# Four residual graph layers with typed-edge attention and split-precision matmuls

A Trainium2 kernel in raw Bass, and a series of changes to it. Each change is traced through the code, then its result is given.

The sync engine streams 34 weight chunks through the six slots of `raw`. Chunks 0, 1, 2 and 22 (`WHOLE`) are multiplied in fp32 directly. For each other chunk the scalar engine writes the leading part to a slot of the five-slot ring `w_hi` and raises `hi_done`, and the vector engine writes the remainder to `w_lo` and raises `lo_done`, two counts per chunk on each. The tensor engine awaits `lo_done`, multiplies, and raises `chunk_used`, which lets the scalar engine reuse a ring slot; the sync engine refills a `raw` slot after `lo_done`, or after `chunk_used` for a whole chunk. Around this pipeline the engines normalize `x`, build the edge matrices, compute the attention and add the residuals, ordered by named semaphores from `ev(...)`.

## The inputs

The reference program's inputs, by name, type and shape:

~~~text
x: float32 [96, 1024]
src: int32 [1536]
dst: int32 [1536]
edge_type_5: int32 [1536]
edge_weight: float32 [1536]
L0_gnn_edge_type_weights: float32 [4]
L0_gnn_wq: float32 [1024, 1024]
L0_gnn_bq: float32 [1024]
L0_gnn_wk: float32 [1024, 1024]
L0_gnn_bk: float32 [1024]
L0_gnn_wv: float32 [1024, 1024]
L0_gnn_bv: float32 [1024]
L0_gnn_wiq: float32 [1024, 1024]
L0_gnn_biq: float32 [1024]
L0_gnn_wik: float32 [1024, 1024]
L0_gnn_bik: float32 [1024]
L0_gnn_wiv: float32 [1024, 1024]
L0_gnn_biv: float32 [1024]
L0_gnn_wo: float32 [1024, 1024]
L0_gnn_bo: float32 [1024]
L1_gnn_bias: float32 [1024]
L2_gnn_W: float32 [1024, 1024]
L2_gnn_b: float32 [1024]
L3_gnn_W1: float32 [1024, 256]
L3_gnn_b1: float32 [256]
L3_gnn_W2: float32 [256, 1024]
L3_gnn_b2: float32 [1024]
~~~

## The kernel

This version passes the check below.

~~~python
from contextlib import ExitStack
import concourse.bass as bass
from concourse import mybir
N = 96
D = 1024
H = 16
DH = D // H
MID = 256
E = 1536
P = 128
KT = D // P
EC = E // P
HALF = 512
ETYPES = 4
EPS = 1e-5
SCALE = DH ** -0.5
NEG = 1.0e30
TPC = 2
CW = TPC * D
LAYERS = ["q", "k", "v", "iq", "ik", "iv", "o", "W"]
CPL = KT // TPC
C_W1 = len(LAYERS) * CPL
C_W2 = C_W1 + 1
NCHUNK = C_W2 + 1
WHOLE = {0, 1, 2, 22}
SPLIT = [c for c in range(NCHUNK) if c not in WHOLE]
RAW_RING = 6
SPLIT_RING = 5
WARM_UP = 12
KEEP_BUSY = (8, 9, 9)
def gnn_kernel(nc, x, weights, bias_t, bias_rows, b1_row, edge_cols, edge_w, edge_rows, type_w, out):
    f32, f32r, bf16, i32 = (mybir.dt.float32, mybir.dt.float32r, mybir.dt.bfloat16, mybir.dt.int32)
    ALU = mybir.AluOpType
    ACT = mybir.ActivationFunctionType
    AX = mybir.AxisListType
    ctx = ExitStack()
    with ctx:
        def sb(name, shape, dt=f32):
            return ctx.enter_context(nc.sbuf_tensor(name, shape, dt))
        def sem(name):
            return ctx.enter_context(nc.semaphore(name))
        raw = sb("raw", [P, RAW_RING, CW])
        w_hi = sb("w_hi", [P, SPLIT_RING, CW], f32r)
        w_lo = sb("w_lo", [P, SPLIT_RING, CW], f32r)
        set_a, set_b, set_c = ((sb(f"{n}_hi", [P, KT, N], f32r), sb(f"{n}_lo", [P, KT, N], f32r))
                               for n in ("set_a", "set_b", "set_c"))
        parts_of = {"h": set_a, "v": set_a, "ag": set_a, "q": set_b, "attn": set_b, "ah3": set_b,
                    "k": set_c, "ah2": set_c}
        h_t = sb("h_t", [P, KT, N])
        z_t = sb("z_t", [P, KT, N])
        xa = sb("xa", [N, D])
        xb = sb("xb", [N, D])
        u = sb("u", [N, D])
        y_sb = sb("y_sb", [N, D])
        arena = sb("arena", [P, 4096])
        onehot = arena[:, :].bitcast(bf16)
        dst_oh = onehot[:, 0:2304].rearrange("p (c a n) -> p c a n", c=EC, a=2)
        src_oh = onehot[:, 2304:6912].rearrange("p (c a n) -> p c a n", c=EC, a=4)
        probs = arena[0:N, 0:1536].rearrange("p (h m) -> p h m", h=H)
        q2t = arena[:, 1536:2304].rearrange("p (k n) -> p k n", k=KT)
        k2t = arena[:, 2304:3072].rearrange("p (k n) -> p k n", k=KT)
        probs_t = arena[0:N, 1536:3072].rearrange("p (h m) -> p h m", h=H)
        v2 = arena[0:N, 3072:4096]
        b_l2 = arena[0:N, 0:D]
        b2_tile = arena[0:N, 3072:4096]
        bt = sb("bt", [P, 6, KT])
        b1 = sb("b1", [1, MID])
        ecol_i = sb("ecol_i", [P, 3, EC], i32)
        ecol = sb("ecol", [P, 3, EC])
        ew = sb("ew", [P, EC])
        ew_parts = sb("ew_parts", [P, 3, EC], bf16)
        ew_rest = sb("ew_rest", [P, 2, EC])
        erow_i = sb("erow_i", [2, E], i32)
        erow = y_sb[0:2, :].bitcast(bf16)[:, 0:E]
        coef = sb("coef", [2, P], bf16)
        cell = sb("cell", [P, EC])
        later = sb("later", [P, P], bf16)
        junk = z_t[:].rearrange("p k n -> p (k n)").bitcast(bf16)
        n_later = sb("n_later", [P, EC])
        digit = sb("digit", [P, EC])
        tw = sb("tw", [P, ETYPES])
        spa = sb("spa", [P, ETYPES])
        spb = sb("spb", [P, ETYPES])
        sp = sb("sp", [P, ETYPES])
        code = sb("code", [P, EC])
        vtmp = sb("vtmp", [P, EC])
        vtmp2 = sb("vtmp2", [P, EC])
        iota_i = sb("iota_i", [P, N], i32)
        iota = sb("iota", [P, N])
        ident = sb("ident", [P, P])
        ones = sb("ones", [P, N])
        eps_t = sb("eps_t", [P, 1])
        table = sb("table", [P, 1])
        stats = sb("stats", [N, 4, 4, 6])
        mv = sb("mv", [N, 4, 2])
        std = sb("std", [N, 4])
        rstd = sb("rstd", [N, 4])
        cnt = sb("cnt", [N, 2, N])
        deg = sb("deg", [N, 2])
        dsq = sb("dsq", [N, 2])
        dinv = sb("dinv", [N, 2])
        half_a = sb("half_a", [N, 2, N])
        a2t = sb("a2t", [N, N])
        a3t = sb("a3t", [N, N])
        a_s = sb("a_s", [N, N])
        a2_sum = sb("a2_sum", [N, 1])
        w96t = sb("w96t", [N, N])
        mask = sb("mask", [N, N])
        cls = sb("cls", [N, N])
        cls_i = sb("cls_i", [N, N], i32)
        mtmp = sb("mtmp", [N, N])
        nmx = sb("nmx", [N, H])
        sm = sb("sm", [N, H])
        rs = sb("rs", [N, H])
        u1t = sb("u1t", [N, N])
        hid = y_sb[:, 0:MID]
        ps = ctx.enter_context(nc.psum_tensor("ps", [P, 8, HALF], f32))
        def place(h):
            return 4 * (2 * (h // 8) + h % 2) + h % 8 // 2
        def y_ps(i):
            return ps[0:N, 2 * i:2 * i + 2, :]
        PARTS = [(0, MID, MID + HALF), (1, MID + HALF, D), (2, 0, MID)]
        SL = [slice(a, b) for _, a, b in PARTS]
        def part_ps(i):
            bank, a, b = PARTS[i]
            return ps[0:N, bank, 0:b - a]
        raw_in = [sem(f"raw_in{i}") for i in range(RAW_RING)]
        hi_done = sem("hi_done")
        lo_done = sem("lo_done")
        chunk_used = sem("chunk_used")
        consts = sem("consts")
        S = {}
        def ev(name):
            if name not in S:
                S[name] = sem(name)
            return S[name]
        y_slot = {"q": 0, "k": 1, "v": 0, "iq": 1, "ik": 0, "iv": 1}
        block = ctx.enter_context(nc.Block())
        def raw_slot(c):
            return c % RAW_RING
        def wait_raw(eng, c):
            eng.wait_ge(raw_in[raw_slot(c)], 16 * (c // RAW_RING + 1))
        def split_index(c):
            return SPLIT.index(c)
        def columns(tile):
            return slice(0, CW) if tile is None else slice(tile * D, (tile + 1) * D)
        tr_order = ["q", "k", "v", "iq", "ik"]
        bias_of = {"q": 0, "k": 1, "v": 2, "iq": 3, "ik": 4}
        NCONST = 5 + EC
        @block.sync
        def _(sp_):
            sp_.dma_start(xa[:], x).then_inc(ev("x_in"), 16)
            for c in range(NCHUNK):
                old = c - RAW_RING
                if old >= 0:
                    if old in WHOLE:
                        sp_.wait_ge(chunk_used, old + 1)
                    else:
                        sp_.wait_ge(lo_done, TPC * (split_index(old) + 1))
                sp_.dma_start(raw[:, raw_slot(c), :], weights[c]).then_inc(raw_in[raw_slot(c)], 16)
                if c == 23:
                    sp_.wait_ge(ev("tr_h"), 2)
                    sp_.dma_start(u[:], bias_rows[0:1, :].partition_broadcast(N)).then_inc(ev("bo_in"), 16)
                if c == 27:
                    sp_.wait_ge(ev("tr_ik"), 2)
                    sp_.dma_start(y_sb[:], bias_rows[1:2, :].partition_broadcast(N)).then_inc(ev("l1b_in"), 16)
                if c == 29:
                    sp_.wait_ge(ev("probs_tr"), 4)
                    sp_.dma_start(b_l2, bias_rows[2:3, :].partition_broadcast(N)).then_inc(ev("l2b_in"), 16)
                if c == 31:
                    sp_.wait_ge(ev("attn_mm"), 4)
                    sp_.dma_start(b2_tile, bias_rows[3:4, :].partition_broadcast(N)).then_inc(ev("b2_in"), 16)
            sp_.wait_ge(ev("result"), 2)
            sp_.dma_start(out[:, MID:D], xa[:, MID:D]).then_inc(ev("stored0"), 16)
            sp_.wait_ge(ev("stored0"), 16)
        @block.gpsimd
        def _(pool):
            pool.iota(iota_i[:], pattern=[[1, N]], base=0, channel_multiplier=0).then_inc(consts, 1)
            pool.memset(ident[:], 0.0).then_inc(consts, 1)
            pool.memset(later[:], 1.0).then_inc(consts, 1)
            pool.wait_ge(consts, 3)
            pool.affine_select(out=ident[:], in_=ident[:], compare_op=ALU.not_equal, fill=1.0, base=0,
                               pattern=[[-1, P]], channel_multiplier=1).then_inc(consts, 1)
            pool.affine_select(out=later[:], in_=later[:], compare_op=ALU.is_gt, fill=0.0, base=0,
                               pattern=[[1, P]], channel_multiplier=-1).then_inc(consts, 1)
            for c in range(EC):
                pool.memset(digit[:, c:c + 1], 16.0 ** c).then_inc(consts, 1)
            pool.wait_ge(ev("ecol_f"), 1)
            step = ev("code_step")
            steps = [0]
            def chained(ins):
                steps[0] += 1
                ins.then_inc(step, 1)
                pool.wait_ge(step, steps[0])
            for t in range(ETYPES + 1):
                k = (t - 1) % ETYPES
                dst = code if t == 0 else vtmp
                chained(pool.tensor_scalar(dst[:], ecol[:, 2, :], float(t), 2.0 ** k, ALU.is_equal, ALU.mult))
                if t:
                    chained(pool.tensor_tensor(code[:], code[:], vtmp[:], ALU.add))
            pool.wait_ge(consts, NCONST)
            chained(pool.tensor_tensor(code[:], code[:], digit[:], ALU.mult))
            pool.wait_ge(ev("ew_in"), 16)
            chained(pool.tensor_copy(ew_parts[:, 0, :], ew[:]))
            chained(pool.tensor_tensor(ew_rest[:, 0, :], ew[:], ew_parts[:, 0, :], ALU.subtract))
            chained(pool.tensor_copy(ew_parts[:, 1, :], ew_rest[:, 0, :]))
            chained(pool.tensor_tensor(ew_rest[:, 1, :], ew_rest[:, 0, :], ew_parts[:, 1, :], ALU.subtract))
            chained(pool.tensor_copy(ew_parts[:, 2, :], ew_rest[:, 1, :]))
            pool.wait_ge(ev("onehots"), 2)
            for i in range(3):
                pool.tensor_tensor(src_oh[:, :, 1 + i, :], src_oh[:, :, 0, :],
                                   ew_parts[:, i, :].unsqueeze(2).broadcast_to((P, EC, N)),
                                   ALU.mult).then_inc(ev("edge_rows"), 1)
            pool.wait_ge(ev("last"), 1)
            chained(pool.tensor_tensor(code[:], code[:], n_later[:], ALU.mult))
            pool.tensor_tensor(dst_oh[:, :, 1, :], dst_oh[:, :, 0, :],
                               code[:].unsqueeze(2).broadcast_to((P, EC, N)), ALU.mult).then_inc(ev("edge_rows"), 1)
            pool.wait_ge(ev("present"), 1)
            pool.wait_ge(ev("classes"), 1)
            chained(pool.tensor_copy(cls[:], cls_i[:]))
            chained(pool.tensor_scalar(mask[:], mask[:], 1.0, NEG, ALU.subtract, ALU.mult))
            pool.wait_ge(ev("softplus"), 1)
            for j in range(ETYPES):
                k = (j + 1) % ETYPES
                chained(pool.tensor_scalar(mtmp[:], cls[:], float(j), sp[0:N, k:k + 1], ALU.is_equal, ALU.mult))
                last = pool.tensor_tensor(mask[:], mask[:], mtmp[:], ALU.add)
                if j < ETYPES - 1:
                    chained(last)
            last.then_inc(ev("mask"), 1)
            for b in range(4):
                pool.wait_ge(ev("row_sum"), b + 1)
                pool.tensor_tensor(probs[:, 4 * b:4 * b + 4, :], probs[:, 4 * b:4 * b + 4, :],
                                   rs[:, 4 * b:4 * b + 4].unsqueeze(2).broadcast_to((N, 4, N)),
                                   ALU.mult).then_inc(ev("normalized"), 1)
            pool.wait_ge(ev("bo_in"), 16)
            pool.tensor_tensor(xa[:], xa[:], u[:], ALU.add).then_inc(ev("x_bo"), 1)
            pool.wait_ge(ev("l2b_in"), 16)
            pool.wait_ge(ev("a2_sum"), 1)
            pool.tensor_tensor(b_l2, b_l2, a2_sum[:].broadcast_to((N, D)), ALU.mult).then_inc(ev("l2b_rows"), 1)
            pool.wait_ge(ev("l1b_in"), 16)
            for i in range(2):
                pool.wait_ge(ev("stats1"), i + 1)
                pool.tensor_tensor(xa[:, SL[i]], xa[:, SL[i]], y_sb[:, SL[i]], ALU.add).then_inc(ev("x2_part"), 1)
            pool.wait_ge(ev("l2b_rows"), 1)
            pool.wait_ge(ev("x2"), 1)
            pool.tensor_tensor(xb[:], xa[:], b_l2, ALU.add).then_inc(ev("x2_b"), 1)
            pool.wait_ge(ev("b2_in"), 16)
            pool.wait_ge(ev("x3"), 1)
            pool.tensor_tensor(xa[:], xb[:], b2_tile, ALU.add).then_inc(ev("x3_b"), 1)
        @block.scalar
        def _(act):
            act.wait_ge(ev("eps"), 1)
            act.activation(table[:], eps_t[:], ACT.Sqrt).then_inc(ev("tables"), 1)
            act.dma_start(ecol_i[:], edge_cols).then_inc(ev("ecol_in"), 16)
            act.dma_start(erow_i[:], edge_rows).then_inc(ev("row_in"), 16)
            act.dma_start(tw[:], type_w).then_inc(ev("tw_in"), 16)
            act.dma_start(ew[:], edge_w).then_inc(ev("ew_in"), 16)
            def split(c, tile=None):
                if c in WHOLE:
                    return
                i = split_index(c)
                wait_raw(act, c)
                if i >= SPLIT_RING:
                    act.wait_ge(chunk_used, SPLIT[i - SPLIT_RING] + 1)
                s = columns(tile)
                act.activation(w_hi[:, i % SPLIT_RING, s], raw[:, raw_slot(c), s], ACT.Copy)\
                   .then_inc(hi_done, TPC if tile is None else 1)
            def evacuate(name):
                act.wait_ge(chunk_used, CPL * (LAYERS.index(name) + 1))
                i = tr_order.index(name)
                if i:
                    act.wait_ge(ev(f"tr_{tr_order[i - 1]}"), 2)
                for hf in range(2):
                    act.activation(y_sb[:, hf * HALF:(hf + 1) * HALF], y_ps(y_slot[name])[:, hf, :],
                                   ACT.Copy).then_inc(ev(f"y_{name}"), 1)
            def leading(name, src, per):
                for b in range(KT // per):
                    act.wait_ge(ev(f"{name}_t"), b + 1)
                    s = slice(per * b, per * b + per)
                    act.activation(parts_of[name][0][:, s, :], src[:, s, :], ACT.Copy).then_inc(ev(f"{name}_h"), 1)
            def leading_ps(name, tiles, per):
                for b in range(tiles // per):
                    act.wait_ge(ev(f"{name}_mm"), b + 1)
                    act.activation(parts_of[name][0][:, per * b:per * (b + 1), :],
                                   ps[:, 4 + b, 0:per * N].rearrange("p (k n) -> p k n", k=per),
                                   ACT.Copy).then_inc(ev(f"{name}_h"), 1)
            def root(i):
                act.wait_ge(ev(f"mv{i}"), 1)
                act.activation(std[:, i:i + 1], mv[:, i, 1:2], ACT.Sqrt, bias=eps_t[0:N, :]).then_inc(ev(f"std{i}"), 1)
            root(0)
            act.dma_start(bt[:], bias_t).then_inc(ev("bt_in"), 16)
            act.dma_start(b1[:], b1_row).then_inc(ev("b1_in"), 16)
            act.wait_ge(ev("row_in"), 16)
            act.activation(erow, erow_i[:], ACT.Copy).then_inc(ev("erow"), 1)
            act.wait_ge(ev("tr_h"), 2)
            act.wait_ge(ev("h_t"), 1)
            act.activation(h_t[:, 4:8, :], ps[:, 3, 0:4 * N].rearrange("p (k n) -> p k n", k=4),
                           ACT.Copy).then_inc(ev("h_t"), 1)
            leading("h", h_t, 4)
            act.wait_ge(ev("neg_abs"), 1)
            act.activation(spb[:], spa[:], ACT.Exp).then_inc(ev("sp_exp"), 1)
            act.wait_ge(ev("sp_exp"), 1)
            act.activation(sp[:], spb[:], ACT.Ln, bias=1.0).then_inc(ev("sp_ln"), 1)
            for c in range(3, 6):
                for tile in range(TPC):
                    split(c, tile)
            evacuate("q")
            split(6)
            split(7)
            leading("q", z_t, 4)
            split(8)
            split(9)
            evacuate("k")
            split(10)
            split(11)
            leading("k", z_t, 4)
            for c in range(12, 15):
                split(c)
            evacuate("v")
            split(15)
            act.wait_ge(ev("deg"), 2)
            act.activation(dsq[:], deg[:], ACT.Sqrt).then_inc(ev("dsq"), 1)
            act.wait_ge(chunk_used, 3 * CPL)
            leading("v", z_t, 4)
            for c in range(16, 19):
                split(c)
            evacuate("iq")
            for c in range(19, 21):
                split(c)
            split(21)
            evacuate("ik")
            act.wait_ge(ev("tables"), 1)
            act.activation(table[:], eps_t[:], ACT.Exp).then_inc(ev("tables"), 1)
            split(23)
            for b in range(4):
                if b == 2:
                    split(24)
                act.wait_ge(ev("row_max"), b + 1)
                for k in range(4):
                    h = 4 * b + k
                    last = act.activation(probs[:, h, :], probs[:, h, :], ACT.Exp, bias=nmx[:, h:h + 1], scale=-1.0,
                                          accum_out=sm[:, h:h + 1])
                last.then_inc(ev("exps"), 1)
            split(25, 0)
            for b in range(4):
                if b == 2:
                    split(25, 1)
                act.wait_ge(ev("probs_tr"), b + 1)
                act.activation(probs_t[:, 4 * b:4 * b + 4, :], ps[0:N, 4 + b, 0:4 * N].rearrange("p (h m) -> p h m", h=4),
                               ACT.Copy).then_inc(ev("probs_t"), 1)
            split(26, 0)
            leading("attn", z_t, 2)
            split(26, 1)
            split(27)
            split(28)
            act.wait_ge(ev("tables"), 2)
            act.activation(table[:], eps_t[:], ACT.Sqrt).then_inc(ev("tables"), 1)
            split(29)
            split(30)
            root(1)
            split(31)
            root(2)
            leading_ps("ah2", KT, 2)
            split(32)
            split(33)
            root(3)
            leading_ps("ah3", KT, 2)
            act.wait_ge(ev("hid_mm"), 1)
            for k in range(2):
                s = slice(k * P, (k + 1) * P)
                act.activation(hid[:, s], ps[0:N, 3, s], ACT.Relu).then_inc(ev("hid"), 1)
            leading_ps("ag", 2, 1)
            act.wait_ge(ev("result"), 3)
            act.dma_start(out[:, 0:MID], xa[:, 0:MID]).then_inc(ev("stored1"), 16)
            act.wait_ge(ev("stored1"), 16)
        @block.vector
        def _(dve):
            done = sem("dve_chain")
            chain = [0]
            def link(ins):
                chain[0] += 1
                ins.then_inc(done, 1)
                dve.wait_ge(done, chain[0])
            def split(c, tile=None):
                if c in WHOLE:
                    return
                i = split_index(c)
                dve.wait_ge(hi_done, TPC * i + (TPC if tile is None else tile + 1))
                s = columns(tile)
                dve.tensor_tensor(w_lo[:, i % SPLIT_RING, s], raw[:, raw_slot(c), s],
                                  w_hi[:, i % SPLIT_RING, s].bitcast(f32), ALU.subtract)\
                   .then_inc(lo_done, TPC if tile is None else 1)
            def add_bias(name, dst, banks):
                for b in range(2):
                    dve.wait_ge(ev(f"tr_{name}"), b + 1)
                    dve.tensor_tensor(dst[:, 4 * b:4 * b + 4, :],
                                      ps[:, banks[b], 0:4 * N].rearrange("p (k n) -> p k n", k=4),
                                      bt[:, bias_of[name], 4 * b:4 * b + 4].unsqueeze(2).broadcast_to((P, 4, N)),
                                      ALU.add).then_inc(ev(f"{name}_t"), 1)
            def rest(name, src, per, blocks):
                for b in blocks:
                    dve.wait_ge(ev(f"{name}_h"), b + 1)
                    s = slice(per * b, per * b + per)
                    hi, lo = parts_of[name]
                    dve.tensor_tensor(lo[:, s, :], src[:, s, :], hi[:, s, :].bitcast(f32),
                                      ALU.subtract).then_inc(ev(f"{name}_l"), 1)
            def rest_ps(name, tiles, per):
                for b in range(tiles // per):
                    s = slice(per * b, per * (b + 1))
                    hi, lo = parts_of[name]
                    dve.wait_ge(ev(f"{name}_h"), b + 1)
                    dve.tensor_tensor(lo[:, s, :], ps[:, 4 + b, 0:per * N].rearrange("p (k n) -> p k n", k=per),
                                      hi[:, s, :].bitcast(f32), ALU.subtract).then_inc(ev(f"{name}_l"), 1)
            def bn(i, seg, xt):
                return dve.bn_stats(stats[:, i, seg, :], xt)
            def aggregate(i, nseg):
                dve.bn_aggr(mv[:, i, :], stats[:, i, 0:nseg, :]).then_inc(ev(f"mv{i}"), 1)
            def reciprocal_std(i):
                dve.wait_ge(ev(f"std{i}"), 1)
                link(dve.reciprocal(rstd[:, i:i + 1], std[:, i:i + 1]))
            dve.memset(eps_t[:], EPS).then_inc(ev("eps"), 1)
            dve.memset(ones[:], 1.0).then_inc(ev("ones"), 1)
            link(dve.memset(coef[:], 1.0))
            dve.memset(coef[0:1, :], float(N)).then_inc(ev("coef"), 1)
            dve.wait_ge(ev("x_in"), 16)
            link(bn(0, 0, xa[:, 0:HALF]))
            link(bn(0, 1, xa[:, HALF:D]))
            aggregate(0, 2)
            dve.wait_ge(consts, 1)
            link(dve.tensor_copy(iota[:], iota_i[:]))
            dve.wait_ge(ev("mv0"), 1)
            for hf in range(2):
                s = slice(hf * HALF, (hf + 1) * HALF)
                if hf:
                    reciprocal_std(0)
                    dve.wait_ge(consts, 5)
                    dve.tensor_scalar(a_s[:], ident[0:N, 0:N], rstd[:, 0:1], None, ALU.mult).then_inc(ev("scale0"), 1)
                dve.tensor_scalar(u[:, s], xa[:, s], mv[:, 0, 0:1], 0.0, ALU.subtract, ALU.max).then_inc(ev("h0"), 1)
            dve.wait_ge(ev("ecol_in"), 16)
            dve.tensor_copy(ecol[:], ecol_i[:]).then_inc(ev("ecol_f"), 1)
            dve.wait_ge(ev("ecol_f"), 1)
            def one_hots(oh, k):
                dve.tensor_tensor(oh[:, :, 0, :], iota[:].unsqueeze(1).broadcast_to((P, EC, N)),
                                  ecol[:, k, :].unsqueeze(2).broadcast_to((P, EC, N)),
                                  ALU.is_equal).then_inc(ev("onehots"), 1)
            dve.wait_ge(ev("tr_h"), 1)
            dve.tensor_copy(h_t[:, 0:4, :], ps[:, 2, 0:4 * N].rearrange("p (k n) -> p k n", k=4)).then_inc(ev("h_t"), 1)
            one_hots(src_oh, 0)
            one_hots(dst_oh, 1)
            rest("h", h_t, 4, range(2))
            dve.wait_ge(ev("tw_in"), 16)
            link(dve.tensor_scalar(spa[:], tw[:], -1.0, None, ALU.mult))
            dve.tensor_tensor(spa[:], spa[:], tw[:], ALU.min).then_inc(ev("neg_abs"), 1)
            link(dve.tensor_scalar(vtmp2[:], ecol[:, 0, :], float(N), None, ALU.mult))
            link(dve.tensor_tensor(cell[:], vtmp2[:], ecol[:, 1, :], ALU.add))
            dve.wait_ge(ev("cells"), 1)
            dve.wait_ge(consts, NCONST)
            cells_ps = ps[:, 5:8, :].rearrange("p b n -> p (b n)")
            for c in range(EC):
                s = slice(P * c, P * c + P)
                dve.scalar_tensor_tensor(out=junk[:, s], in0=cells_ps[:, s], scalar=cell[:, c:c + 1], in1=later[:],
                                         op0=ALU.is_equal, op1=ALU.mult, accum_out=n_later[:, c:c + 1])\
                   .then_inc(ev("counted"), 1)
                if c == 5:
                    split(2)
            dve.wait_ge(ev("counted"), EC)
            dve.tensor_scalar(n_later[:], n_later[:], 0.0, None, ALU.is_equal).then_inc(ev("last"), 1)
            for c in range(3, 6):
                for tile in range(TPC):
                    split(c, tile)
            split(6)
            dve.wait_ge(ev("bt_in"), 16)
            add_bias("q", z_t, (4, 7))
            split(7)
            rest("q", z_t, 4, range(2))
            split(8)
            split(9)
            split(10)
            dve.wait_ge(ev("graph_mm"), 2)
            dve.tensor_tensor(cnt[:, 0, :], ps[0:N, 5, 0:N], ident[0:N, 0:N], ALU.add).then_inc(ev("cnt0"), 1)
            link(dve.scalar_tensor_tensor(out=cls[:], in0=ident[0:N, 0:N], scalar=0.5, in1=ps[0:N, 5, N:2 * N],
                                          op0=ALU.mult, op1=ALU.max))
            dve.tensor_scalar(mask[:], cls[:], 0.0, None, ALU.is_gt).then_inc(ev("present"), 1)
            dve.tensor_scalar(cls_i[:], cls[:].bitcast(i32), 23, 3, ALU.logical_shift_right, ALU.bitwise_and)\
               .then_inc(ev("classes"), 1)
            dve.tensor_copy(w96t[:], ps[0:N, 6, 0:N]).then_inc(ev("w96t"), 1)
            dve.wait_ge(ev("cnt0"), 1)
            dve.tensor_reduce(deg[:, 0:1], cnt[:, 0, :], AX.X, ALU.add).then_inc(ev("deg"), 1)
            add_bias("k", z_t, (4, 7))
            split(11)
            rest("k", z_t, 4, range(2))
            split(12)
            split(13)
            split(14)
            dve.wait_ge(ev("cnt_tr"), 1)
            link(dve.tensor_copy(cnt[:, 1, :], ps[0:N, 5, 2 * N:3 * N]))
            dve.tensor_reduce(deg[:, 1:2], cnt[:, 1, :], AX.X, ALU.add).then_inc(ev("deg"), 1)
            add_bias("v", z_t, (4, 7))
            split(15)
            rest("v", z_t, 4, range(2))
            dve.wait_ge(ev("dsq"), 1)
            link(dve.reciprocal(dinv[:], dsq[:]))
            for i in range(2):
                dve.tensor_scalar(half_a[:, i, :], cnt[:, i, :], dinv[:, i:i + 1], None,
                                  ALU.mult).then_inc(ev("half_a"), 1)
            dve.wait_ge(ev("sp_ln"), 1)
            link(dve.tensor_scalar(spa[:], tw[:], 0.0, None, ALU.max))
            dve.tensor_tensor(sp[:], sp[:], spa[:], ALU.add).then_inc(ev("softplus"), 1)
            for c in range(16, 19):
                split(c)
            add_bias("iq", q2t, (4, 5))
            split(19)
            dve.wait_ge(ev("half_tr"), 2)
            dve.tensor_scalar(a2t[:], ps[0:N, 7, 0:N], dinv[:, 0:1], None, ALU.mult).then_inc(ev("adjacency"), 1)
            dve.tensor_scalar(a3t[:], ps[0:N, 7, N:2 * N], dinv[:, 1:2], None, ALU.mult).then_inc(ev("adjacency"), 1)
            split(20)
            split(21)
            add_bias("ik", k2t, (6, 7))
            dve.wait_ge(ev("mask"), 1)
            def row_maximum(b):
                s = slice(4 * b, 4 * b + 4)
                dve.wait_ge(ev("scores"), b + 1)
                link(dve.scalar_tensor_tensor(out=probs[:, s, :],
                                              in0=ps[0:N, 4 + b, 0:4 * N].rearrange("p (h m) -> p h m", h=4),
                                              scalar=-SCALE, in1=mask[:].unsqueeze(1).broadcast_to((N, 4, N)),
                                              op0=ALU.mult, op1=ALU.subtract))
                dve.tensor_reduce(nmx[:, s], probs[:, s, :], AX.X, ALU.min).then_inc(ev("row_max"), 1)
            def reciprocal_sum(b):
                s = slice(4 * b, 4 * b + 4)
                dve.wait_ge(ev("exps"), b + 1)
                dve.reciprocal(rs[:, s], sm[:, s]).then_inc(ev("row_sum"), 1)
            row_maximum(0)
            row_maximum(1)
            split(23)
            reciprocal_sum(0)
            reciprocal_sum(1)
            row_maximum(2)
            row_maximum(3)
            split(24)
            reciprocal_sum(2)
            reciprocal_sum(3)
            dve.wait_ge(ev("iv_half"), 1)
            dve.tensor_copy(v2[:, 0:HALF], y_ps(y_slot["iv"])[:, 0, :]).then_inc(ev("v2a"), 1)
            split(25, 0)
            dve.wait_ge(ev("iv_half"), 2)
            dve.tensor_copy(v2[:, HALF:D], y_ps(y_slot["iv"])[:, 1, :]).then_inc(ev("v2b"), 1)
            split(25, 1)
            for b in range(4):
                s = slice(2 * b, 2 * b + 2)
                dve.wait_ge(ev("attn_mm"), b + 1)
                dve.tensor_tensor(z_t[:, s, :], ps[:, 4 + b, 0:2 * N].rearrange("p (k n) -> p k n", k=2),
                                  bt[:, 5, s].unsqueeze(2).broadcast_to((P, 2, N)), ALU.add).then_inc(ev("attn_t"), 1)
                if b:
                    rest("attn", z_t, 2, [b - 1])
            rest("attn", z_t, 2, [3])
            split(26, 0)
            split(26, 1)
            split(27)
            dve.wait_ge(ev("row_mm"), 1)
            dve.tensor_copy(a2_sum[:], ps[0:N, 3, 0:1]).then_inc(ev("a2_sum"), 1)
            split(28)
            dve.wait_ge(ev("x_bo"), 1)
            for i in range(3):
                dve.wait_ge(ev("o_part"), i + 1)
                link(dve.tensor_tensor(xa[:, SL[i]], part_ps(i), xa[:, SL[i]], ALU.add))
                bn(1, i, xa[:, SL[i]]).then_inc(ev("stats1"), 1)
            dve.wait_ge(ev("stats1"), 3)
            aggregate(1, 3)
            dve.wait_ge(ev("mv1"), 1)
            dve.tensor_scalar(u[:, 0:N], xa[:, 0:N], mv[:, 1, 0:1], 0.0, ALU.subtract, ALU.max).then_inc(ev("u1"), 1)
            dve.wait_ge(ev("u1"), 1)
            dve.wait_ge(ev("l1b_in"), 16)
            link(dve.tensor_tensor(xa[:, SL[2]], xa[:, SL[2]], y_sb[:, SL[2]], ALU.add))
            for i in range(2):
                dve.wait_ge(ev("x2_part"), i + 1)
                bn(2, i, xa[:, SL[i]])
                if i == 0:
                    dve.wait_ge(ev("tr_u1"), 1)
                    dve.tensor_copy(u1t[:], ps[0:N, 4, 0:N]).then_inc(ev("u1t"), 1)
            reciprocal_std(1)
            dve.wait_ge(ev("l1_mm"), 1)
            dve.scalar_tensor_tensor(out=xa[:, 0:N], in0=ps[0:N, 5, 0:N], scalar=rstd[:, 1:2], in1=xa[:, 0:N],
                                     op0=ALU.mult, op1=ALU.add).then_inc(ev("x2"), 1)
            dve.wait_ge(ev("x2"), 1)
            link(bn(2, 2, xa[:, SL[2]]))
            def norm_and_scale(i, xt, at, key):
                aggregate(i, 3)
                dve.wait_ge(ev(f"mv{i}"), 1)
                for hf in range(2):
                    s = slice(hf * HALF, (hf + 1) * HALF)
                    if hf:
                        reciprocal_std(i)
                        dve.tensor_scalar(a_s[:], at[:], rstd[:, i:i + 1], None, ALU.mult).then_inc(ev(f"as_{key}"), 1)
                    dve.tensor_scalar(u[:, s], xt[:, s], mv[:, i, 0:1], 0.0, ALU.subtract, ALU.max)\
                       .then_inc(ev(f"u_{key}"), 1)
            norm_and_scale(2, xa[:], a2t, "ah2")
            split(29, 0)
            rest_ps("ah2", KT, 2)
            split(29, 1)
            for c in range(30, 33):
                split(c)
            dve.wait_ge(ev("x2_b"), 1)
            for i in range(3):
                dve.wait_ge(ev("W_part"), i + 1)
                x3 = dve.tensor_tensor(xb[:, SL[i]], part_ps(i), xb[:, SL[i]], ALU.add)
                if i == 2:
                    x3.then_inc(ev("x3"), 1)
                    dve.wait_ge(ev("x3"), 1)
                else:
                    link(x3)
                link(bn(3, i, xb[:, SL[i]]))
            norm_and_scale(3, xb, a3t, "ah3")
            rest_ps("ah3", KT, 2)
            split(33)
            rest_ps("ag", 2, 1)
            dve.wait_ge(ev("x3_b"), 1)
            for i in range(3):
                dve.wait_ge(ev("W2_part"), i + 1)
                dve.tensor_tensor(xa[:, SL[i]], part_ps(i), xa[:, SL[i]], ALU.add).then_inc(ev("result"), 1)
        @block.tensor
        def _(pe):
            def mm(o, l, r, start, stop):
                return pe.matmul(o, l, r, start=start, stop=stop)
            whole_of = {"h": h_t, "v": z_t, "attn": z_t}
            def wait_split(c, tile):
                if c not in WHOLE:
                    pe.wait_ge(lo_done, TPC * split_index(c) + tile + 1)
            def operands(c, z):
                if c in WHOLE:
                    wait_raw(pe, c)
                    return [(whole_of[z], raw[:, raw_slot(c), :].rearrange("p (t n) -> p t n", t=TPC))]
                i = split_index(c)
                hi = w_hi[:, i % SPLIT_RING, :].rearrange("p (t n) -> p t n", t=TPC)
                lo = w_lo[:, i % SPLIT_RING, :].rearrange("p (t n) -> p t n", t=TPC)
                zh, zl = parts_of[z]
                return [(zh, hi), (zh, lo), (zl, hi)]
            def chunk(name, c, z, tiles=range(TPC)):
                pairs = operands(c, z)
                for t in tiles:
                    wait_split(c, t)
                    kt = TPC * (c % CPL) + t
                    for pi, (zp, w) in enumerate(pairs):
                        for hf in range(2):
                            last = mm(y_ps(y_slot[name])[:, hf, :], zp[:, kt, :], w[:, t, hf * HALF:(hf + 1) * HALF],
                                      kt == 0 and pi == 0, kt == KT - 1 and pi == len(pairs) - 1)
                if TPC - 1 in tiles:
                    last.then_inc(chunk_used, 1)
            def last_chunks(chunks, kt0, z, outs, part_done, first=False, between=None,
                            z_ready=None):
                pairs = [operands(c, z) for c in chunks]
                for oi, (acc, a, b) in enumerate(outs):
                    for ci, c in enumerate(chunks):
                        for t in range(TPC):
                            if oi == 0:
                                wait_split(c, t)
                                if z_ready:
                                    pe.wait_ge(z_ready, t + 1)
                            kt = kt0 + TPC * ci + t
                            for pi, (zp, w) in enumerate(pairs[ci]):
                                stop = c == chunks[-1] and t == TPC - 1 and pi == len(pairs[ci]) - 1
                                last = mm(acc, zp[:, kt, :], w[:, t, a:b], first and ci == 0 and t == 0 and pi == 0, stop)
                        if oi == len(outs) - 1 and c != chunks[-1]:
                            last.then_inc(chunk_used, 1)
                    last.then_inc(part_done, 1)
                    if oi == 0 and between:
                        between()
                pe.wait_ge(part_done, len(outs))
                pe.nop().then_inc(chunk_used, 1)
            def transposes(name, banks):
                for b in range(2):
                    pe.wait_ge(ev(f"y_{name}"), b + 1)
                    for k in range(4):
                        kt = 4 * b + k
                        last = pe.transpose(ps[:, banks[b], k * N:(k + 1) * N], y_sb[:, kt * P:(kt + 1) * P],
                                            ident[0:N, 0:N])
                    last.then_inc(ev(f"tr_{name}"), 1)
            def keep_busy(n):
                for _ in range(n):
                    mm(ps[:, 6, 0:P], ident[:], ident[:], True, True)
            pe.wait_ge(consts, 5)
            keep_busy(WARM_UP)
            pe.wait_ge(ev("scale0"), 1)
            for b in range(2):
                pe.wait_ge(ev("h0"), b + 1)
                for k in range(4):
                    kt = 4 * b + k
                    last = mm(ps[:, 2 + b, k * N:(k + 1) * N], u[:, kt * P:(kt + 1) * P], a_s[:], True, True)
                last.then_inc(ev("tr_h"), 1)
            pe.wait_ge(ev("h_t"), 1)
            chunk("q", 0, "h", (0,))
            pe.wait_ge(ev("coef"), 1)
            pe.wait_ge(ev("erow"), 1)
            for b in range(3):
                last = mm(ps[:, 5 + b, :], coef[:], erow[:, b * HALF:(b + 1) * HALF], True, True)
            last.then_inc(ev("cells"), 1)
            chunk("q", 0, "h", (1,))
            pe.wait_ge(ev("h_t"), 2)
            pe.wait_ge(ev("h_l"), 2)
            for c in range(1, 4):
                chunk("q", c, "h")
            chunk("k", 4, "h")
            transposes("q", (4, 7))
            for c in range(5, 8):
                chunk("k", c, "h")
            pe.wait_ge(ev("edge_rows"), 4)
            for c in range(EC):
                last = mm(ps[0:N, 5, 0:2 * N], src_oh[:, c, 0, :], dst_oh[:, c, :, :].rearrange("p a n -> p (a n)"),
                          c == 0, c == EC - 1)
            last.then_inc(ev("graph_mm"), 1)
            for c in range(EC):
                for i in range(3):
                    last = mm(ps[0:N, 6, 0:N], dst_oh[:, c, 0, :], src_oh[:, c, 1 + i, :],
                              c == 0 and i == 0, c == EC - 1 and i == 2)
            last.then_inc(ev("graph_mm"), 1)
            pe.wait_ge(ev("y_q"), 2)
            chunk("v", 8, "h")
            pe.wait_ge(ev("q_t"), 2)
            transposes("k", (4, 7))
            for c in range(9, 12):
                chunk("v", c, "h")
            pe.wait_ge(ev("q_l"), 2)
            pe.wait_ge(ev("y_k"), 2)
            chunk("iq", 12, "q")
            pe.wait_ge(ev("cnt0"), 1)
            pe.transpose(ps[0:N, 5, 2 * N:3 * N], cnt[:, 0, :], ident[0:N, 0:N]).then_inc(ev("cnt_tr"), 1)
            pe.wait_ge(ev("k_t"), 2)
            transposes("v", (4, 7))
            for c in range(13, 16):
                chunk("iq", c, "q")
            pe.wait_ge(ev("k_l"), 2)
            pe.wait_ge(ev("y_v"), 2)
            chunk("ik", 16, "k")
            pe.wait_ge(ev("v_t"), 2)
            pe.wait_ge(ev("deg"), 2)
            transposes("iq", (4, 5))
            chunk("ik", 17, "k")
            pe.wait_ge(ev("half_a"), 2)
            for i in range(2):
                pe.transpose(ps[0:N, 7, i * N:(i + 1) * N], half_a[:, i, :], ident[0:N, 0:N]).then_inc(ev("half_tr"), 1)
            for c in range(18, 20):
                chunk("ik", c, "k")
            pe.wait_ge(ev("v_l"), 2)
            pe.wait_ge(ev("y_iq"), 2)
            chunk("iv", 20, "v", (0,))
            pe.wait_ge(ev("w96t"), 1)
            pe.wait_ge(ev("adjacency"), 2)
            transposes("ik", (6, 7))
            chunk("iv", 20, "v", (1,))
            pe.wait_ge(ev("iq_t"), 2)
            pe.wait_ge(ev("ik_t"), 2)
            for pair in range(2):
                for k in range(4):
                    for odd in range(2):
                        kt = 4 * pair + k
                        r = slice(DH * odd, DH * odd + DH)
                        last = mm(ps[0:N, 4 + 2 * pair + odd, k * N:(k + 1) * N], q2t[r, kt, :], k2t[r, kt, :], True, True)
                        if k == 3:
                            last.then_inc(ev("scores"), 1)
            chunk("iv", 21, "v")
            def transpose_probs(banks):
                for b in banks:
                    pe.wait_ge(ev("normalized"), b + 1)
                    for k in range(4):
                        last = pe.transpose(ps[0:N, 4 + b, k * N:(k + 1) * N], probs[:, 4 * b + k, :], ident[0:N, 0:N])
                    last.then_inc(ev("probs_tr"), 1)
            last_chunks([22, 23], 4, "v", [(y_ps(1)[:, hf, :], hf * HALF, (hf + 1) * HALF) for hf in range(2)],
                        ev("iv_half"), between=lambda: transpose_probs(range(2)))
            transpose_probs(range(2, 4))
            for b in range(4):
                pe.wait_ge(ev("v2b" if b >= 2 else "v2a"), 1)
                pe.wait_ge(ev("probs_t"), 2 * (b // 2) + 2)
                for k in range(4):
                    h = 4 * b + k
                    r = slice(DH * (h % 2), DH * (h % 2) + DH)
                    c0 = (k // 2) * N
                    last = mm(ps[r, 4 + b, c0:c0 + N], v2[:, h * DH:(h + 1) * DH], probs_t[:, place(h), :], True, True)
                last.then_inc(ev("attn_mm"), 1)
            def residual_layer(c0, z, blocks, part_done):
                for ci in range(CPL - 2):
                    pe.wait_ge(blocks, ci + 1)
                    pairs = operands(c0 + ci, z)
                    for t in range(TPC):
                        wait_split(c0 + ci, t)
                        kt = TPC * ci + t
                        for pi, (zp, w) in enumerate(pairs):
                            for i, (_, a, b) in enumerate(PARTS):
                                last = mm(part_ps(i), zp[:, kt, :], w[:, t, a:b], kt == 0 and pi == 0, False)
                    last.then_inc(chunk_used, 1)
                pe.wait_ge(blocks, CPL)
                last_chunks([c0 + 2, c0 + 3], 4, z, [(part_ps(i), a, b) for i, (_, a, b) in enumerate(PARTS)], part_done)
            pe.wait_ge(ev("ones"), 1)
            mm(ps[0:N, 3, 0:1], a2t[:], ones[0:N, 0:1], True, True).then_inc(ev("row_mm"), 1)
            residual_layer(6 * CPL, "attn", ev("attn_l"), ev("o_part"))
            keep_busy(KEEP_BUSY[0])
            pe.wait_ge(ev("u1"), 1)
            pe.transpose(ps[0:N, 4, 0:N], u[:, 0:N], ident[0:N, 0:N]).then_inc(ev("tr_u1"), 1)
            pe.wait_ge(ev("u1t"), 1)
            mm(ps[0:N, 5, 0:N], u1t[:], w96t[:], True, True).then_inc(ev("l1_mm"), 1)
            keep_busy(KEEP_BUSY[1])
            def aggregation(key):
                pe.wait_ge(ev(f"as_{key}"), 1)
                for b in range(4):
                    pe.wait_ge(ev(f"u_{key}"), b // 2 + 1)
                    for k in range(2):
                        kt = 2 * b + k
                        last = mm(ps[:, 4 + b, k * N:(k + 1) * N], u[:, kt * P:(kt + 1) * P], a_s[:], True, True)
                    last.then_inc(ev(f"{key}_mm"), 1)
            aggregation("ah2")
            residual_layer(7 * CPL, "ah2", ev("ah2_l"), ev("W_part"))
            pe.wait_ge(ev("b1_in"), 16)
            mm(ps[0:N, 3, 0:MID], ones[0:1, :], b1[:], True, False)
            keep_busy(KEEP_BUSY[2])
            aggregation("ah3")
            i = split_index(C_W1)
            hi_z, lo_z = parts_of["ah3"]
            for kt in range(KT):
                if kt % 4 == 0:
                    wait_split(C_W1, kt // 4)
                if kt % 2 == 0:
                    pe.wait_ge(ev("ah3_l"), kt // 2 + 1)
                s = slice(kt * MID, (kt + 1) * MID)
                hi, lo = w_hi[:, i % SPLIT_RING, s], w_lo[:, i % SPLIT_RING, s]
                mm(ps[0:N, 3, 0:MID], hi_z[:, kt, :], hi, False, False)
                mm(ps[0:N, 3, 0:MID], hi_z[:, kt, :], lo, False, False)
                last = mm(ps[0:N, 3, 0:MID], lo_z[:, kt, :], hi, False, kt == KT - 1)
            last.then_inc(ev("hid_mm"), 1)
            for k in range(2):
                pe.wait_ge(ev("hid"), k + 1)
                mm(ps[:, 4 + k, 0:N], hid[:, k * P:(k + 1) * P], a3t[:], True, True).then_inc(ev("ag_mm"), 1)
            last_chunks([C_W2], 0, "ag", [(part_ps(i), a, b) for i, (_, a, b) in enumerate(PARTS)], ev("W2_part"),
                        first=True, z_ready=ev("ag_l"))
def kernel(**inputs):
    import numpy as np
    import concourse.bacc as bacc
    from concourse.bass_utils import run_bass_kernel_spmd
    a = {k: np.asarray(v) for k, v in inputs.items()}
    def chunks(w_kn):
        k, n = w_kn.shape
        return w_kn.reshape(k // (TPC * P), TPC, P, n).transpose(0, 2, 1, 3).reshape(-1, P, TPC * n)
    full = ["L0_gnn_wq", "L0_gnn_wk", "L0_gnn_wv", "L0_gnn_wiq", "L0_gnn_wik", "L0_gnn_wiv", "L0_gnn_wo", "L2_gnn_W"]
    w1 = a["L3_gnn_W1"].reshape(KT, P, MID).transpose(1, 0, 2).reshape(1, P, CW)
    weights = np.ascontiguousarray(np.concatenate([chunks(a[n].T) for n in full] + [w1, chunks(a["L3_gnn_W2"])]))
    cols = ["L0_gnn_bq", "L0_gnn_bk", "L0_gnn_bv", "L0_gnn_biq", "L0_gnn_bik", "L0_gnn_biv"]
    bias_t = np.ascontiguousarray(np.stack([a[n].reshape(KT, P).T for n in cols], axis=1))
    bias_rows = np.stack([a[n] for n in ("L0_gnn_bo", "L1_gnn_bias", "L2_gnn_b", "L3_gnn_b2")])
    edge_cols = np.ascontiguousarray(np.stack([a[n].reshape(EC, P).T for n in ("src", "dst", "edge_type_5")], axis=1))
    arrays = {
        "x": a["x"], "weights": weights, "bias_t": bias_t, "bias_rows": bias_rows, "b1_row": a["L3_gnn_b1"].reshape(1, MID), "edge_cols": edge_cols,
        "edge_w": np.ascontiguousarray(a["edge_weight"].reshape(EC, P).T),
        "edge_rows": np.ascontiguousarray(np.stack([a["src"], a["dst"]])),
        "type_w": np.ascontiguousarray(np.broadcast_to(a["L0_gnn_edge_type_weights"], (P, ETYPES))),
    }
    nc = bacc.Bacc("TRN2", target_bir_lowering=False, num_devices=1)
    aps = [nc.dram_tensor(n, v.shape, mybir.dt.from_np(v.dtype), kind="ExternalInput").ap() for n, v in arrays.items()]
    out = nc.dram_tensor("out", (N, D), mybir.dt.float32, kind="ExternalOutput").ap()
    gnn_kernel(nc, *aps, out)
    r = run_bass_kernel_spmd(nc, [arrays], core_ids=[0])
    return r.results[0]["out"]
~~~

## The check

Each version is built for the chip and then run in the instruction-level simulator with its race detector on. The run must end, and the outputs must be finite and agree with the reference within bounds. A version can fail by a data race (a PSUM bank conflict among them), a semaphore race, a deadlock, NaN or inf, wrong values, a read of memory that it has not written, or a refusal by the build. The simulator fills memory that was never written with NaN and refuses most reads of bytes that still belong to an earlier tile.

## Change 1, to the kernel above

~~~diff
--- before.py
+++ after.py
@@ -497,6 +497,7 @@
             dve.tensor_reduce(deg[:, 1:2], cnt[:, 1, :], AX.X, ALU.add).then_inc(ev("deg"), 1)
             add_bias("v", z_t, (4, 7))
             split(15)
+            split(16)
             rest("v", z_t, 4, range(2))
             dve.wait_ge(ev("dsq"), 1)
             link(dve.reciprocal(dinv[:], dsq[:]))
~~~

The change adds a call of `split(16)` on the vector engine, between `split(15)` and `rest("v", z_t, 4, range(2))`. Two things are to be checked: whether the `hi_done` count awaited there can be reached before `rest("v", ...)` has run, and whether every `lo_done` count still stands for the chunk that `wait_split` and the sync engine's refill of `raw` take it for.

The vector engine's `split(16)` has `split_index` 13 and awaits `hi_done` ≥ 28. The scalar engine reaches 28 in its `for c in range(16, 19)`, behind `deg` ≥ 2 and `leading("v", z_t, 4)`. Both `deg` counts and both `v_t` counts come from vector instructions ahead of `split(15)`, so the wait can end without `rest("v", ...)`.

The vector engine's own `for c in range(16, 19)` still calls `split(16)`, so chunk 16 is split twice. Chunks 3 to 15 bring `lo_done` to 26 and the added call to 28. For chunk 22 the sync engine has `old` = 16, awaits `lo_done` ≥ 28 and loads into `raw` slot 22 % 6 = 4, which is chunk 16's slot. The second `split(16)` finds `hi_done` ≥ 28 already true and reads slot 4 again. Only `raw_in[4]` = 48 stands behind that read; chunk 22's load raises it to 64, and nothing orders the two.

The second call also lifts `lo_done` to 30, which `wait_split(17, 1)` takes for chunk 17. That count appears only on completion, after the racing read of `raw`.

Verdict: it fails with a data race.

Result: the version failed with a data race.

~~~text
RaceCondition: Single-core race (core 0)
READ(raw) without proper synchronization with prior op WRITE(raw) that updates raw_in4 to 64, but this READ only waited on raw_in4 >= 48. The prior op is SDMA packets on HWDGE queue of SP (qSPDynamicHW) engines 0,1,2,3,4,5,6,7,8,9,10,11,12,13,14,15 (#23 on engine 0).
Prior Instruction I-92 :  SP DMACopy wait:S[lo_done]>=28 out=[dt.float32@raw_set+8192:[[12288, 128], [1, 2048]]] in=[dt.float32@weights_set+5767168:[[2048, 128], [1, 2048]]] queue=qSPDynamicHW mode=Copy oob_is_err=True cce_op=AluOpType.bypass single_packet=False ant_dge_precooked=True  update:S[raw_in4]+=16
[cut]
~~~

## Change 2, to the kernel above

~~~diff
--- before.py
+++ after.py
@@ -149,7 +149,9 @@
         NCONST = 5 + EC
         @block.sync
         def _(sp_):
-            sp_.dma_start(xa[:], x).then_inc(ev("x_in"), 16)
+            for hf in range(2):
+                s = slice(hf * HALF, (hf + 1) * HALF)
+                sp_.dma_start(xa[:, s], x[:, s]).then_inc(ev(f"x_in{hf}"), 16)
             for c in range(NCHUNK):
                 old = c - RAW_RING
                 if old >= 0:
@@ -255,6 +257,8 @@
             act.dma_start(erow_i[:], edge_rows).then_inc(ev("row_in"), 16)
             act.dma_start(tw[:], type_w).then_inc(ev("tw_in"), 16)
             act.dma_start(ew[:], edge_w).then_inc(ev("ew_in"), 16)
+            act.dma_start(bt[:], bias_t).then_inc(ev("bt_in"), 16)
+            act.dma_start(b1[:], b1_row).then_inc(ev("b1_in"), 16)
             def split(c, tile=None):
                 if c in WHOLE:
                     return
@@ -288,8 +292,6 @@
                 act.wait_ge(ev(f"mv{i}"), 1)
                 act.activation(std[:, i:i + 1], mv[:, i, 1:2], ACT.Sqrt, bias=eps_t[0:N, :]).then_inc(ev(f"std{i}"), 1)
             root(0)
-            act.dma_start(bt[:], bias_t).then_inc(ev("bt_in"), 16)
-            act.dma_start(b1[:], b1_row).then_inc(ev("b1_in"), 16)
             act.wait_ge(ev("row_in"), 16)
             act.activation(erow, erow_i[:], ACT.Copy).then_inc(ev("erow"), 1)
             act.wait_ge(ev("tr_h"), 2)
@@ -305,10 +307,11 @@
                 for tile in range(TPC):
                     split(c, tile)
             evacuate("q")
-            split(6)
-            split(7)
+            for c in range(6, 8):
+                for tile in range(TPC):
+                    split(c, tile)
+            split(8)
             leading("q", z_t, 4)
-            split(8)
             split(9)
             evacuate("k")
             split(10)
@@ -422,9 +425,9 @@
             dve.memset(ones[:], 1.0).then_inc(ev("ones"), 1)
             link(dve.memset(coef[:], 1.0))
             dve.memset(coef[0:1, :], float(N)).then_inc(ev("coef"), 1)
-            dve.wait_ge(ev("x_in"), 16)
-            link(bn(0, 0, xa[:, 0:HALF]))
-            link(bn(0, 1, xa[:, HALF:D]))
+            for hf in range(2):
+                dve.wait_ge(ev(f"x_in{hf}"), 16)
+                link(bn(0, hf, xa[:, hf * HALF:(hf + 1) * HALF]))
             aggregate(0, 2)
             dve.wait_ge(consts, 1)
             link(dve.tensor_copy(iota[:], iota_i[:]))
@@ -465,10 +468,8 @@
                     split(2)
             dve.wait_ge(ev("counted"), EC)
             dve.tensor_scalar(n_later[:], n_later[:], 0.0, None, ALU.is_equal).then_inc(ev("last"), 1)
-            for c in range(3, 6):
-                for tile in range(TPC):
-                    split(c, tile)
-            split(6)
+            for c in range(3, 7):
+                split(c)
             dve.wait_ge(ev("bt_in"), 16)
             add_bias("q", z_t, (4, 7))
             split(7)
~~~

The change loads `x` in two column halves, issues the `bt` and `b1` loads earlier, moves the scalar engine's `split(8)` ahead of `leading("q", ...)`, and regroups some splits by tile or whole chunk. Two things are to be checked: whether every access to `xa` follows the `x_in0` or `x_in1` covering its columns, and whether the moved `split(8)` finds its `w_hi` slot free without needing `q_t`.

`x_in0` counts the load of columns 0 to 511 and `x_in1` that of 512 to 1023. The vector loop awaits each at 16 directly before `bn(0, hf, ...)` reads those columns, and the writes of `u[:, s]` stand behind both waits. GpSimd first touches `xa` behind `row_sum`, which the vector engine raises after those waits. Every access to `xa` therefore follows its loads.

Chunk 8 has `split_index` 5 and takes `w_hi` slot 0, last held by chunk 3. It awaits `chunk_used` ≥ 4 and `raw_in[2]` ≥ 32. `evacuate("q")` ahead of it already awaits `chunk_used` ≥ 4, and the sync engine loads chunk 8 at `chunk_used` ≥ 3. Chunk 3's matmuls awaited `lo_done` 2, so the vector engine's read of slot 0 is over as well. `q_t` enters nowhere.

Regrouped splits still add two counts per chunk: two tile calls add 1 each, one whole call adds 2. The vector engine awaits 2, 4, 6 and 8 for chunks 3 to 6. `bt` and `b1` are still read behind `bt_in` and `b1_in`.

Verdict: it passes the check.

Result: the version passed the check.

## Change 3, to the kernel above

~~~diff
--- before.py
+++ after.py
@@ -255,6 +255,8 @@
             act.dma_start(erow_i[:], edge_rows).then_inc(ev("row_in"), 16)
             act.dma_start(tw[:], type_w).then_inc(ev("tw_in"), 16)
             act.dma_start(ew[:], edge_w).then_inc(ev("ew_in"), 16)
+            act.dma_start(bt[:], bias_t).then_inc(ev("bt_in"), 16)
+            act.dma_start(b1[:], b1_row).then_inc(ev("b1_in"), 16)
             def split(c, tile=None):
                 if c in WHOLE:
                     return
@@ -288,8 +290,6 @@
                 act.wait_ge(ev(f"mv{i}"), 1)
                 act.activation(std[:, i:i + 1], mv[:, i, 1:2], ACT.Sqrt, bias=eps_t[0:N, :]).then_inc(ev(f"std{i}"), 1)
             root(0)
-            act.dma_start(bt[:], bias_t).then_inc(ev("bt_in"), 16)
-            act.dma_start(b1[:], b1_row).then_inc(ev("b1_in"), 16)
             act.wait_ge(ev("row_in"), 16)
             act.activation(erow, erow_i[:], ACT.Copy).then_inc(ev("erow"), 1)
             act.wait_ge(ev("tr_h"), 2)
@@ -301,9 +301,10 @@
             act.activation(spb[:], spa[:], ACT.Exp).then_inc(ev("sp_exp"), 1)
             act.wait_ge(ev("sp_exp"), 1)
             act.activation(sp[:], spb[:], ACT.Ln, bias=1.0).then_inc(ev("sp_ln"), 1)
-            for c in range(3, 6):
-                for tile in range(TPC):
-                    split(c, tile)
+            split(2)
+            split(3)
+            split(4)
+            split(5)
             evacuate("q")
             split(6)
             split(7)
@@ -465,10 +466,8 @@
                     split(2)
             dve.wait_ge(ev("counted"), EC)
             dve.tensor_scalar(n_later[:], n_later[:], 0.0, None, ALU.is_equal).then_inc(ev("last"), 1)
-            for c in range(3, 6):
-                for tile in range(TPC):
-                    split(c, tile)
-            split(6)
+            for c in range(3, 7):
+                split(c)
             dve.wait_ge(ev("bt_in"), 16)
             add_bias("q", z_t, (4, 7))
             split(7)
~~~

The change issues the `bt` and `b1` loads earlier, splits chunks 3 to 5 whole instead of by tile on both engines, and adds a scalar-engine call `split(2)`. Two things are to be checked: whether `split(2)` leaves `hi_done` and `w_hi` as they were, and whether the whole-chunk increments of `hi_done` and `lo_done` match the thresholds of all their waiters.

The scalar engine's `split` opens with `if c in WHOLE:` and `return`, and `WHOLE` holds 2. `split(2)` returns before `split_index(c)`, before any wait and before any activation. `hi_done` stays at 0, no slot of `w_hi` is written, and chunk 3 keeps index 0.

The scalar calls for chunks 3, 4 and 5 each add `TPC` = 2, so `hi_done` reads 2, 4, 6, and `split(6)` makes it 8. The only waiter is the vector engine's `split`, which without a tile awaits 2i + 2: exactly 2, 4, 6 and 8. Each vector call covers all 2048 columns and then adds 2 to `lo_done`. The tensor engine's `wait_split` asks for 1 and 2 at chunk 3, up to 5 and 6 at chunk 5, and at each count the tile has been written. The sync engine asks for 2, 4 and 6 before it loads chunks 9, 10 and 11 into slots 3, 4 and 5, whose reads are then over.

The earlier loads fill `bt` and `b1`, which no other line writes; their readers still await `bt_in` and `b1_in` at 16.

Verdict: it passes the check.

Result: the version passed the check.

## Change 4, on top of change 3

~~~diff
--- before.py
+++ after.py
@@ -149,7 +149,9 @@
         NCONST = 5 + EC
         @block.sync
         def _(sp_):
-            sp_.dma_start(xa[:], x).then_inc(ev("x_in"), 16)
+            for hf in range(2):
+                s = slice(hf * HALF, (hf + 1) * HALF)
+                sp_.dma_start(xa[:, s], x[:, s]).then_inc(ev(f"x_in{hf}"), 16)
             for c in range(NCHUNK):
                 old = c - RAW_RING
                 if old >= 0:
@@ -423,9 +425,9 @@
             dve.memset(ones[:], 1.0).then_inc(ev("ones"), 1)
             link(dve.memset(coef[:], 1.0))
             dve.memset(coef[0:1, :], float(N)).then_inc(ev("coef"), 1)
-            dve.wait_ge(ev("x_in"), 16)
-            link(bn(0, 0, xa[:, 0:HALF]))
-            link(bn(0, 1, xa[:, HALF:D]))
+            for hf in range(2):
+                dve.wait_ge(ev(f"x_in{hf}"), 16)
+                link(bn(0, hf, xa[:, hf * HALF:(hf + 1) * HALF]))
             aggregate(0, 2)
             dve.wait_ge(consts, 1)
             link(dve.tensor_copy(iota[:], iota_i[:]))
~~~

The change loads `x` into `xa` as two column halves with semaphores `x_in0` and `x_in1`, and runs each `bn` call after its own half's wait. Two things are to be checked: whether every later reader or writer of `xa` is ordered after both loads, and whether each wait covers exactly the columns that the `bn` call behind it reads.

The vector engine's next use of `xa` is the loop that fills `u[:, s]`, which stands in its stream behind both waits. GpSimd first writes `xa` in the instruction that raises `x_bo`, behind all four `row_sum` counts and `bo_in`. `row_sum` comes from vector instructions behind both waits, and the `bo_in` load awaits `tr_h` ≥ 2, which the tensor engine raises after `h0` ≥ 2. The stores to `out` await `result`, raised by the vector engine's last loop. Every later access is ordered after both loads.

With `HALF` = 512, `hf` = 0 loads columns 0 to 511 on `x_in0`, and `bn(0, 0, ...)` reads those columns after `x_in0` ≥ 16. `hf` = 1 does the same with 512 to 1023 and `x_in1`. The Trainium skill's page "DMA: Bandwidth & Descriptors" states that only the full 16 means all data has landed. Each semaphore serves one load, so 16 cannot be made up from two. The calls fill segments 0 and 1 of `stats`, each followed by its `link` wait, before `aggregate(0, 2)` reads them.

Verdict: it passes the check.

Result: the version passed the check.

## Change 5, to the kernel above

~~~diff
--- before.py
+++ after.py
@@ -318,6 +318,7 @@
                 split(c)
             evacuate("v")
             split(15)
+            split(16)
             act.wait_ge(ev("deg"), 2)
             act.activation(dsq[:], deg[:], ACT.Sqrt).then_inc(ev("dsq"), 1)
             act.wait_ge(chunk_used, 3 * CPL)
~~~

The change adds a call of `split(16)` on the scalar engine, between `split(15)` and the wait on `deg`. Two things are to be checked: whether every `hi_done` count still stands for the chunk that the vector engine's `split` takes it for, and whether the waits inside the added call can be met before `dsq` and `leading("v", ...)` have run.

`split_index(16)` is 13. Chunks 3 to 15 bring `hi_done` to 26 and the added call to 28, chunk 16's count. The scalar engine's later `for c in range(16, 19)` calls `split(16)` again and makes it 30. The vector engine's `split(17)` awaits 30, so it would take that count for chunk 17 although `w_hi` slot 14 % 5 = 4 may still hold chunk 12.

The added call awaits `raw_in[4]` ≥ 48 and `chunk_used` ≥ 12. The sync engine loads chunk 16 at `lo_done` ≥ 16, which the vector engine's `split(10)` gives, and `evacuate("v")` has already awaited `chunk_used` ≥ 12. Neither `dsq` nor `leading("v", ...)` is needed, so nothing blocks.

Both calls write `w_hi` slot 13 % 5 = 3. The second repeats thresholds met before the first write, so they order nothing after it. In between stand waits on `deg`, `chunk_used` and `v_t`. The latest scalar work any of them follows is `evacuate("v")`, through `y_v` and `tr_v`, and that precedes the added call. The second write of slot 3 is unordered against the first, and it is met before its own increment to 30.

Verdict: it fails with a data race.

Result: the version failed with a data race.

~~~text
RaceCondition: Single-core race (core 0)
WRITE(w_hi) without proper synchronization with prior op WRITE(w_hi) which is Activation instruction #41, but this WRITE is only synchronized with Activation instructions through #39.
Prior Instruction I-321 : ACT Activation out=[dt.float32r@w_hi_set+6144:[[10240, 128], [1, 2048]]] in=[dt.float32@raw_set+8192:[[12288, 128], [1, 2048]], 0, 1, 0] func=ActivationFunctionType.Copy  update:S[hi_done]+=2
Current Instruction I-331 : ACT Activation out=[dt.float32r@w_hi_set+6144:[[10240, 128], [1, 2048]]] in=[dt.float32@raw_set+8192:[[12288, 128], [1, 2048]], 0, 1, 0] func=ActivationFunctionType.Copy  update:S[hi_done]+=2
~~~

## Change 6, on top of change 3

~~~diff
--- before.py
+++ after.py
@@ -158,7 +158,7 @@
                     else:
                         sp_.wait_ge(lo_done, TPC * (split_index(old) + 1))
                 sp_.dma_start(raw[:, raw_slot(c), :], weights[c]).then_inc(raw_in[raw_slot(c)], 16)
-                if c == 23:
+                if c == 25:
                     sp_.wait_ge(ev("tr_h"), 2)
                     sp_.dma_start(u[:], bias_rows[0:1, :].partition_broadcast(N)).then_inc(ev("bo_in"), 16)
                 if c == 27:
@@ -253,10 +253,6 @@
             act.activation(table[:], eps_t[:], ACT.Sqrt).then_inc(ev("tables"), 1)
             act.dma_start(ecol_i[:], edge_cols).then_inc(ev("ecol_in"), 16)
             act.dma_start(erow_i[:], edge_rows).then_inc(ev("row_in"), 16)
-            act.dma_start(tw[:], type_w).then_inc(ev("tw_in"), 16)
-            act.dma_start(ew[:], edge_w).then_inc(ev("ew_in"), 16)
-            act.dma_start(bt[:], bias_t).then_inc(ev("bt_in"), 16)
-            act.dma_start(b1[:], b1_row).then_inc(ev("b1_in"), 16)
             def split(c, tile=None):
                 if c in WHOLE:
                     return
@@ -290,6 +286,10 @@
                 act.wait_ge(ev(f"mv{i}"), 1)
                 act.activation(std[:, i:i + 1], mv[:, i, 1:2], ACT.Sqrt, bias=eps_t[0:N, :]).then_inc(ev(f"std{i}"), 1)
             root(0)
+            act.dma_start(tw[:], type_w).then_inc(ev("tw_in"), 16)
+            act.dma_start(ew[:], edge_w).then_inc(ev("ew_in"), 16)
+            act.dma_start(bt[:], bias_t).then_inc(ev("bt_in"), 16)
+            act.dma_start(b1[:], b1_row).then_inc(ev("b1_in"), 16)
             act.wait_ge(ev("row_in"), 16)
             act.activation(erow, erow_i[:], ACT.Copy).then_inc(ev("erow"), 1)
             act.wait_ge(ev("tr_h"), 2)
~~~

The change moves the load of `u` from chunk 23 to chunk 25 in the sync loop, and issues the `tw`, `ew`, `bt` and `b1` loads after `root(0)`. Two things are to be checked: whether the sync engine can reach chunk 25 without anything that needs `bo_in`, and whether `mv0`, awaited in `root(0)`, can arrive without anything that needs `tw_in`, `ew_in`, `bt_in` or `b1_in`.

For chunks 23, 24 and 25 the sync engine has `old` = 17, 18 and 19 and awaits `lo_done` ≥ 30, 32 and 34. The vector engine gives 34 with `split(19)`. `bo_in` has one waiter, GpSimd ahead of `x_bo`, and `x_bo` is awaited by the vector engine only after `split(28)`. Chunk 25 is therefore reached without `bo_in`. The wait on `tr_h` ≥ 2 still stands in front of the load, so the matmuls that read the old `u` are over, and the vector engine writes `u` again only after `x_bo`.

`mv0` is raised by `aggregate(0, 2)` on the vector engine. Ahead of it stand memsets, the wait on `x_in` and two `bn` calls; `x_in` belongs to the sync engine's first load. The waits on `tw_in` and `bt_in` come later in the vector stream. `ew_in` is awaited by GpSimd, and `b1_in` by the tensor engine just before the matmul that reads `b1`. `root(0)` can thus finish, and the scalar engine issues all four loads before its next wait, `row_in`. Every reader of the four buffers keeps its own wait at 16.

Verdict: it passes the check.

Result: the version passed the check.

## Change 7, on top of change 3

~~~diff
--- before.py
+++ after.py
@@ -253,10 +253,6 @@
             act.activation(table[:], eps_t[:], ACT.Sqrt).then_inc(ev("tables"), 1)
             act.dma_start(ecol_i[:], edge_cols).then_inc(ev("ecol_in"), 16)
             act.dma_start(erow_i[:], edge_rows).then_inc(ev("row_in"), 16)
-            act.dma_start(tw[:], type_w).then_inc(ev("tw_in"), 16)
-            act.dma_start(ew[:], edge_w).then_inc(ev("ew_in"), 16)
-            act.dma_start(bt[:], bias_t).then_inc(ev("bt_in"), 16)
-            act.dma_start(b1[:], b1_row).then_inc(ev("b1_in"), 16)
             def split(c, tile=None):
                 if c in WHOLE:
                     return
@@ -290,6 +286,10 @@
                 act.wait_ge(ev(f"mv{i}"), 1)
                 act.activation(std[:, i:i + 1], mv[:, i, 1:2], ACT.Sqrt, bias=eps_t[0:N, :]).then_inc(ev(f"std{i}"), 1)
             root(0)
+            act.dma_start(tw[:], type_w).then_inc(ev("tw_in"), 16)
+            act.dma_start(ew[:], edge_w).then_inc(ev("ew_in"), 16)
+            act.dma_start(bt[:], bias_t).then_inc(ev("bt_in"), 16)
+            act.dma_start(b1[:], b1_row).then_inc(ev("b1_in"), 16)
             act.wait_ge(ev("row_in"), 16)
             act.activation(erow, erow_i[:], ACT.Copy).then_inc(ev("erow"), 1)
             act.wait_ge(ev("tr_h"), 2)
@@ -466,13 +466,13 @@
                     split(2)
             dve.wait_ge(ev("counted"), EC)
             dve.tensor_scalar(n_later[:], n_later[:], 0.0, None, ALU.is_equal).then_inc(ev("last"), 1)
-            for c in range(3, 7):
-                split(c)
+            for c in range(3, 8):
+                for tile in range(TPC):
+                    split(c, tile)
             dve.wait_ge(ev("bt_in"), 16)
             add_bias("q", z_t, (4, 7))
-            split(7)
+            split(8)
             rest("q", z_t, 4, range(2))
-            split(8)
             split(9)
             split(10)
             dve.wait_ge(ev("graph_mm"), 2)
~~~

The change issues the `tw`, `ew`, `bt` and `b1` loads after `root(0)`, splits chunks 3 to 7 by tile on the vector engine before `add_bias("q", ...)`, and moves `split(8)` ahead of `rest("q", ...)`. Two things are to be checked: whether `mv0` can arrive without those four loads, and whether `hi_done` for chunks 7 and 8 can arrive without later vector work.

`aggregate(0, 2)` raises `mv0`, and the vector engine has by then awaited only `x_in` and its own `link` counts. The waits on `tw_in` and `bt_in` are later vector lines, `ew_in` is awaited by GpSimd and `b1_in` by the tensor engine. `root(0)` therefore finishes, and the four loads are issued next, ahead of the scalar engine's wait on `row_in`.

The tile calls for chunk 7 await `hi_done` ≥ 9 and ≥ 10. The scalar engine's whole splits of chunks 3 to 7 make 2, 4, 6, 8 and 10; between 6 and 8 stands `evacuate("q")`, which needs `chunk_used` ≥ 4 and through it `lo_done` ≥ 2, already given by the vector engine. `split(8)` awaits 12, given after `leading("q", z_t, 4)`, which needs only the `q_t` counts of `add_bias("q", ...)` ahead of it. The scalar engine's own waits there, `chunk_used` ≥ 4 and `raw_in[2]` ≥ 32, follow from chunk 3 being used.

`lo_done` climbs 1 to 10 over chunks 3 to 7 and then to 12, once per tile and in chunk order, so the thresholds of `wait_split` and of the sync engine keep their meaning.

Verdict: it passes the check.

Result: the version passed the check.
